# A change to a kernel

A Trainium2 kernel in raw Bass. Each change is traced through the code before it is run; then its result is given, and at the end why.

## The inputs

From the reference program:

~~~python
kernel_name = 'mk_xattn_ffn_d4_seqx_r8_a8e6a6'
~~~

The reference program's inputs, by name, type and shape:

~~~text
x: float32 [4, 512, 128]
ctx_1024: float32 [4, 77, 128]
mask_1xSxS2_ff0: float32 [1, 512, 77]
mask_BxSxS2_bk0: bool [4, 512, 77]
L0_xattn_fm_w: float32 [8, 8]
L0_xattn_fm_b: float32 [8]
L0_xattn_fc_w: float32 [128, 256]
L0_xattn_fc_b: float32 [128]
L0_ffn_Wg: float32 [128, 8]
L0_ffn_Ws1: float32 [128, 256]
L0_ffn_Ws3: float32 [128, 256]
L0_ffn_Ws2: float32 [256, 128]
L0_ffn_We1: float32 [8, 128, 256]
L0_ffn_We3: float32 [8, 128, 256]
L0_ffn_We2: float32 [8, 256, 128]
L1_xattn_Wq: float32 [128, 128]
L1_xattn_bq: float32 [128]
L1_xattn_Wk: float32 [128, 128]
L1_xattn_bk: float32 [128]
L1_xattn_Wv: float32 [128, 128]
L1_xattn_bv: float32 [128]
L1_xattn_Wo: float32 [128, 128]
L1_xattn_bo: float32 [128]
L1_ffn_gate_w: float32 [8, 128]
L1_ffn_gate_b: float32 [8]
L1_ffn_w1: float32 [8, 128, 512]
L1_ffn_b1: float32 [8, 512]
L1_ffn_w2: float32 [8, 512, 128]
L1_ffn_b2: float32 [8, 128]
L2_xattn_kernel_q: float32 [1, 1, 128, 128]
L2_xattn_kernel_k: float32 [1, 1, 128, 128]
L2_xattn_kernel_v: float32 [1, 1, 128, 128]
L2_xattn_bias_q: float32 [128]
L2_xattn_bias_k: float32 [128]
L2_xattn_bias_v: float32 [128]
L2_ffn_W1: float32 [512, 128]
L2_ffn_b1: float32 [512]
L2_ffn_W2: float32 [128, 512]
L2_ffn_b2: float32 [128]
L2_ffn_scale: float32 []
L3_xattn_Wq: float32 [128, 128]
L3_xattn_Wkv: float32 [128, 256]
L3_xattn_Wproj: float32 [128, 128]
L3_xattn_bproj: float32 [128]
L3_ffn_ln1_g: float32 [128]
L3_ffn_ln1_b: float32 [128]
L3_ffn_ln2_g: float32 [128]
L3_ffn_ln2_b: float32 [128]
L3_ffn_wq: float32 [128, 128]
L3_ffn_bq: float32 [128]
L3_ffn_wk: float32 [128, 128]
L3_ffn_bk: float32 [128]
L3_ffn_wv: float32 [128, 128]
L3_ffn_bv: float32 [128]
L3_ffn_wo: float32 [128, 128]
L3_ffn_bo: float32 [128]
L3_ffn_gate_w: float32 [128, 8]
L3_ffn_gate_b: float32 [8]
L3_ffn_w1: float32 [8, 128, 512]
L3_ffn_b1: float32 [8, 512]
L3_ffn_w2: float32 [8, 512, 128]
L3_ffn_b2: float32 [8, 128]
~~~

## The kernel

This version passes the check below. Parts that the changes do not touch are left out, as marked.

~~~python
from contextlib import ExitStack
from itertools import islice
import numpy as np
import concourse.bass as bass
from concourse import mybir
F32 = mybir.dt.float32
F32R = mybir.dt.float32r
BF16 = mybir.dt.bfloat16
U8 = mybir.dt.uint8
I32 = mybir.dt.int32
ALU = mybir.AluOpType
ACT = mybir.ActivationFunctionType
AX = mybir.AxisListType.X
NB, S, D, NK, NH = 4, 512, 128, 77, 16
NKP = NK + 1
CK = NB * NKP
# ... lines 17 to 44 left out
    def wait_ge(self, sem, value):
        if value and self.met.get(sem.name, 0) < value:
            self.met[sem.name] = value
            self.e.wait_ge(sem, value)
# ... lines 49 to 56 left out
class Banks:
# ... lines 58 to 62 left out
    def only(self, places, paired=False):
# ... lines 64 to 68 left out
    def take_at(self, k, signal, *key):
        free = self.ends.get(k)
        self.ends[k] = (signal, key)
        self.place[signal, key] = k
        return free[0].at(*free[1]) if free else (None, 0)
    def take(self, signal, *key):
# ... lines 75 to 78 left out
        return k, self.take_at(k, signal, *key)
    def take_pair(self, signal, *key):
        k = [k for k in self.order if k ^ 1 in self.order][0] & 6
        self.order = [x for x in self.order if x & 6 != k] + [k, k + 1]
        frees = [self.take_at(k + n, signal, *key) for n in (1, 0)]
        return k, frees
    def of(self, signal, *key):
        return self.place.get((signal, key), 0)
# ... lines 87 to 114 left out
def program(nc, A, out):
    with ExitStack() as ctx:
# ... lines 117 to 122 left out
        def mm(e, o, l, r, first=True, last=True):
            return e.matmul(o, l, r, start=first, stop=last, skip_group_check=True)
        PS = ctx.enter_context(nc.psum_tensor("PS", [128, 8, 512], F32))
        X = sb("X", NB * 512)
# ... lines 127 to 143 left out
        HT = sb("HT", 2 * 512)
# ... lines 145 to 149 left out
        ident = sb("ident", 128)
# ... lines 151 to 180 left out
        Hv = [Ht[:, 0:512], Ht[:, 512:1024], None]
        HTv = [HT[:, 0:512], HT[:, 512:1024]]
# ... lines 183 to 260 left out
        class Att:
            def __init__(self, vd, scale, wq, wk, wv, wo, bq, bk, bv, n0, ready, expo=False, mask=False):
                self.vd, self.scale, self.nq = vd, scale, vd // 8
                self.wq, self.wk, self.wv, self.wo, self.bq, self.bk, self.bv = wq, wk, wv, wo, bq, bk, bv
# ... lines 265 to 277 left out
        class Self:
            vd, scale, ready = 8, r8, "l3s"
            wq, wk, wv, wo = w4[:, 0:128], w4[:, 128:256], w4[:, 256:384], one(w4[:, 384:512])
# ... lines 281 to 312 left out
        turned, projected, raw, mxT = signal("turned"), signal("projected"), signal("raw"), signal("mxT")
# ... lines 314 to 317 left out
        hT, qact, kact, kcA, expd, xone = signal("hT"), signal("qact"), signal("kact"), signal("kcA"), signal("expd"), signal("xone")
# ... lines 319 to 322 left out
        rmax, mtc, vprep, otc, den_, onorm, resid = (signal("rmax"), signal("mtc"), signal("vprep"), signal("otc"), signal("den"),
                                                     signal("onorm"), signal("resid"))
# ... lines 325 to 328 left out
        banks = Banks(range(8))
# ... lines 330 to 340 left out
        def h_free(i):
# ... lines 342 to 351 left out
            return projected.at(j, att[kind].nq - 1)
# ... lines 353 to 362 left out
            return finT.at(23, 3) if s >= 2 else scored.at(22, 3, 3)
        def ks_free(s):
            return scored.at("s", s - 3, 3, 1) if s >= 3 else scored.at(23, 3, 3)
        def half(j):
            return slice(64 * (j // 2), 64 * (j // 2) + 64)
        before = {2: 0, 3: 1, 8: 2, 9: 3, 10: 8, 11: 9, 20: 10, 21: 11, 22: 20, 23: 21}
        def mx_free(key):
            return mxT.at(before[key[0]]) if key[0] in before else init.at("mxc")
        def rt_free(key):
            if key[0] == "r":
                return route_.at("p0", 1, "slot", 2 + key[1]) if key[1] < 2 else route_.at("r", key[1] - 2, "w")
            if key[0] == "r3":
                return onorm.at(22 + key[1], 3) if key[1] < 2 else route_.at("p3", 0, "slot", key[1] - 2)
            i = key[0]
            if i < 8:
                return route_.at("p0", 0, "slot", i - 6) if i >= 6 else (None, 0)
            return route_.at("r", i - 18, "w") if i < 22 else onorm.at(i - 2, 3)
        def ot_free(key):
            if key[0] == "s":
                return finT.at(*(("s", key[1] // 4) if key[1] >= 0 else (22,)), 3)
            i = key[0]
            if i in before:
                return e0.at("d", 2 * NT0 - 1) if i == 8 else q0o[1][1].all() if i == 9 else finT.at(before[i], 3)
            return ld["zero0"].all() if i == 0 else xl[3].all() if i == 20 else (None, 0)
        def oc_free(key):
            if key[0] == "s":
                return outp.at(*(("s", key[1] - 1) if key[1] else (23,)))
            i = key[0]
            return vprep.at("l0", 3) if i == 0 else capU.at(7, 3) if i == 20 else outp.at(3 if i == 8 else i - 1)
        def tensor(e, w):
            def turn(i):
                k, free = banks.take(hT, i)
                w.wait_ge(*free)
                w.wait_ge(*normed.at(i))
                w.wait_ge(*ld["c"].all())
                H = H0[units[i][1]] if units[i][0] == "l0f" else Hv[i % 2]
                for t in range(4):
                    m = e.transpose(PS[:, k, 128 * t:128 * t + 128], H[:, 128 * t:128 * t + 128], ident[:, :])
                m.then_inc(*turned(i))
                banks.hold(k)
                yield
                banks.free(k)
                yield
            def norm(i):
                return none()
            def prepare(a):
                w.wait_ge(*ld[a.ready].all())
                w.wait_ge(*ld["ctx"].all())
                if a.expo:
                    w.wait_ge(*init.at("blk"))
                for c in range(a.nq):
                    k, free = banks.take(kact, a.n0, c)
                    w.wait_ge(*free)
                    mm(e, PS[:, k, 0:CK], a.wk[:, c, :], CT[:, :]).then_inc(*kproj(a.n0, c))
                    banks.hold(k)
                    yield
                    banks.free(k)
                yield
                n = NH * a.vd
                if a.expo:
                    w.wait_ge(*init.at("wvp"))
                for b in range(NB):
                    k, free = banks.take(vprep, a.ready, b)
                    w.wait_ge(*free)
                    mm(e, PS[0:NK, k, 0:n], CT[:, NKP * b:NKP * b + NK], a.wv).then_inc(*vproj(a.ready, b))
                    banks.hold(k)
                    yield
                    banks.free(k)
            def front(i):
                kind, b = units[i]
                if kind == "l2x":
                    yield from turn(i)
                    yield from l2x_front(i)
                elif kind == "l2f":
                    yield from turn(i)
                    yield from l2f_front(i)
                else:
                    yield from cross_front(i)
# ... lines 441 to 458 stand in the diff
                a, Q = att[kind], queries_at(i)
                rn = 4 // a.nq
                w.wait_ge(*kcA.at(a.n0, a.nq - 1))
                w.wait_ge(*kcD.at(a.n0, a.nq - 1))
                w.wait_ge(*qact.at(i, a.nq - 1))
                for t in range(4):
                    for c in range(a.nq):
                        for j in range(4):
                            if c == 0:
                                w.wait_ge(*banks.take_at(j, rmax, i, t))
                            m = mm(e, PS[:, j, 308 // a.nq * c:308 // a.nq * (c + 1)], Q[32 * j:32 * j + 32, c, 128 * t:128 * t + 128],
                                   a.km[32 * j:32 * j + 32, b, rn * c:rn * c + rn, :], True, not a.mask)
                    if a.mask:
                        w.wait_ge(*masks.at("l3x"))
                        for j in range(4):
                            m = mm(e, PS[:, j, 0:308], mkb[0:NK, 512 * b + 128 * t:512 * b + 128 * t + 128], negI[0:NK, 0:308], False, True)
                    m.then_inc(*raw(i, t))
                    yield
                w.wait_ge(*banks.take_at(3, mtc, i))
                w.wait_ge(*rmax.at(i, "all"))
                for t in range(4):
                    m = e.transpose(PS[:, 3, 128 * t:128 * t + 128], MXc[i % 2][:, t, :].bitcast(F32), ident[:, :])
                m.then_inc(*mxT(i))
                yield
            def back(i):
                kind, b = units[i]
                if kind == "l2x":
                    yield from l2x_back(i)
                elif kind == "l2f":
                    yield from l2f_back(i)
                else:
                    yield from cross_back(i)
            def values(i, r):
                a, b = att[units[i][0]], units[i][1]
                w.wait_ge(*banks.take_at(0, otc, i, r))
                w.wait_ge(*vprep.at(a.ready, 3))
                if a.expo:
                    w.wait_ge(*vact.at(3))
                w.wait_ge(*expd.at(i, r, 3))
                for j in range(4):
                    m = mm(e, PS[32 * j:32 * j + 32, 0, :], vall[0:NK, b, 4 * r + j, :], slot[aslots.of(weighed, i, r, j)][0:NK, :])
                m.then_inc(*weighed(i, r))
                for j in range(4):
                    weighed.also(i, r, j)
            def cross_back(i):
                kind, b = units[i]
                a, Q = att[kind], queries_at(i)
                w.wait_ge(*mtc.at(i))
                w.wait_ge(*init.at("sel"))
                for r in range(4):
                    for j in range(4):
                        w.wait_ge(*banks.take_at(4 + j, expd, i, r, j))
                        mm(e, PS[0:NK, 4 + j, :], a.km[32 * j:32 * j + 32, b, r, :], Q[32 * j:32 * j + 32, r * a.nq // 4, :], True, False)
                    for j in range(4):
                        m = mm(e, PS[0:NK, 4 + j, :], SEL[32 * j:32 * j + 32, r, 0:NK], MTc[i % 2][32 * j:32 * j + 32, :], False, not a.mask)
                        if not a.mask:
                            m.then_inc(*scored(i, r, j))
                    if a.mask:
                        for j in range(4):
                            m = mm(e, PS[0:NK, 4 + j, :], negI[0:NK, 0:NK], mkb[0:NK, 512 * b:512 * b + 512], False, True)
                            m.then_inc(*scored(i, r, j))
                    yield
                    if r:
                        values(i, r - 1)
                        yield
            def finish(a, key, fixed):
                nc2 = NH * a.vd // 128
                for j in range(4):
                    k, free = (2 + j % 2, banks.take_at(2 + j % 2, onorm, *key, j)) if fixed else banks.take(onorm, *key, j)
                    w.wait_ge(*free)
                    w.wait_ge(*(ots if key[0] == "s" else otc).at(*key, 3))
                    for hg in range(4):
                        m = e.transpose(PS[:, k, 128 * hg:128 * hg + 128], outputs_at(key, hg)[:, 128 * j:128 * j + 128], ident[:, :])
                    m.then_inc(*finT(*key, j))
                    yield
                for c in range(nc2):
                    k, free = (2 + c, banks.take_at(2 + c, oc, *key, c)) if fixed else banks.take(oc, *key, c)
                    w.wait_ge(*free)
                    for j in range(4):
                        w.wait_ge(*onorm.at(*key, j))
                        m = e.transpose(PS[:, k, 128 * j:128 * j + 128], ON[:, 256 * j + 128 * c:256 * j + 128 * c + 128], ident[:, :])
                    m.then_inc(*finN(*key, c))
                    yield
                k, free = (2, banks.take_at(2, resid, *key)) if fixed else banks.take(resid, *key)
# ... lines 543 to 556 left out
            def gate(b):
# ... lines 558 to 561 left out
                w.wait_ge(*hT.at(i))
                w.wait_ge(*ld["c2"].all())
                for t in range(4):
                    m = mm(e, PS[:, k, 8 * t:8 * t + 8], HTv[i % 2][:, 128 * t:128 * t + 128], gates[:, 0:8])
# ... lines 566 to 574 left out
                R = rt[:, 512 * (i % 2):512 * (i % 2) + 448]
# ... lines 576 to 581 left out
            def shared(b):
                i = 4 + b
                w.wait_ge(*ld["l0f"].all())
                for c in range(2):
                    for u in range(2):
                        k, free = banks.take(*((glu, i, c) if u else (silu, i, c)))
                        w.wait_ge(*free)
                        w.wait_ge(*hT.at(i))
                        mm(e, PS[:, k, :], W13[:, 8, 256 * u + 128 * c:256 * u + 128 * c + 128], HTv[i % 2]).then_inc(*up0(i, c, u))
# ... lines 591 to 612 left out
            def experts0():
                reg = {}
                def turn0(q):
# ... lines 616 to 619 left out
                    for t in range(n):
                        m = e.transpose(PS[:, k, 128 * t:128 * t + 128], raws0[q % 2][:, 128 * t:128 * t + 128], ident[:, :])
# ... lines 622 to 635 left out
                def middle(i):
# ... lines 637 to 639 left out
                    for c in range(2):
                        m = e.transpose(PS[:, k, 128 * c:128 * c + 128], hid0[i % 3][:, 128 * c:128 * c + 128], ident[:, :])
                    m.then_inc(*e0("m", i))
                    yield
                def down(i):
                    q, t = tiles0[i]
                    k = 6 + q % 2
                    if t == 0:
                        w.wait_ge(*banks.take_at(k, d0e if q % 2 else a0e, "o", q))
# ... lines 649 to 657 left out
            def route(b):
# ... lines 659 to 662 left out
                for t in range(4):
                    m = e.transpose(PS[:, k, 128 * t:128 * t + 128], row1[b % 2][:, t, 0:128], ident[:, :])
# ... lines 665 to 678 left out
                R = rt[:, 512 * (b % 2):512 * (b % 2) + 512]
# ... lines 680 to 682 left out
            def capacity():
                w.wait_ge(*ld["l1f"].all())
                def turn1(x):
# ... lines 686 to 688 left out
                    for n, (s, c) in enumerate(CP):
                        m = e.transpose(PS[:, k, s:s + c], raws1[x % R1][0:c, n, 0:128], ident[0:c, 0:c])
# ... lines 691 to 729 left out
            def l2x_front(i):
                k, free = banks.take(act2, i, "q")
                w.wait_ge(*free)
                w.wait_ge(*hT.at(i))
                mm(e, PS[:, k, :], S2v[:, 0:128], HTv[i % 2]).then_inc(*pe2(i, "q"))
                yield
            def l2x_back(i):
# ... lines 737 to 747 left out
                P = slot[aslots.of(pe2, i, "o")]
                for t in range(4):
                    m = mm(e, PS[:, k, 128 * t:128 * t + 128], P[0:NK, 128 * t:128 * t + 128], VP[0:NK, 128 * b:128 * b + 128])
# ... lines 751 to 771 left out
            def l2f_back(i):
                par = i % 2
                w1, w2 = W1x[:, 512 * par:512 * par + 512], W2x[:, 512 * par:512 * par + 512]
                for c in range(4):
                    k, free = banks.take(act2, i, "up", c)
                    w.wait_ge(*free)
                    w.wait_ge(*hT.at(i))
                    w.wait_ge(*dve2.at(i, "w1"))
                    mm(e, PS[:, k, :], w1[:, 128 * c:128 * c + 128], HTv[par]).then_inc(*pe2(i, "up", c))
# ... lines 781 to 795 left out
            def self_norms(b):
                par = b % 2
                yield from idle(8)
                k, free = banks.take(hT, "s", b)
                w.wait_ge(*free)
                w.wait_ge(*normed.at("s", b))
                for t in range(4):
                    m = e.transpose(PS[:, k, 128 * t:128 * t + 128], Hv[par][:, 128 * t:128 * t + 128], ident[:, :])
# ... lines 804 to 810 left out
                w.wait_ge(*hT.at("s", b))
                w.wait_ge(*ld["l3s"].all())
                for c in range(4):
                    m = mm(e, PS[:, k, 128 * c:128 * c + 128], HTv[par][:, 128 * c:128 * c + 128], a4.wv)
# ... lines 815 to 818 left out
                for n, wt in enumerate((a4.wq, a4.wk)):
                    k, free = banks.take(qsplit, "n", b, n)
                    w.wait_ge(*free)
                    mm(e, PS[:, k, :], wt, HTv[par]).then_inc(*projected("n", b, n))
                    yield
            def first(s):
                b, g = s // 4, s % 4
                w.wait_ge(*pinit.at("sel"))
                for n, (N, done) in enumerate(((QN[b % 2], qact), (KNv[b % 2], kact))):
# ... lines 828 to 831 left out
                    mm(e, PS[:, k, :], SELm[:, 2 * n + 1, g, :], N[1], False, True).then_inc(*(kproj if n else projected)("s", s))
                    yield from idle(3 if n else 2)
            def second(s):
                Q, K = QS[s % 3], KS[s % 3]
                w.wait_ge(*qact.at("s", s))
# ... lines 837 to 846 left out
            def maxima(s):
# ... lines 848 to 850 left out
                e.transpose(PS[0:16, k, 0:128], MXs[s % 2].bitcast(F32), ident[:, :]).then_inc(*mxT("s", s))
# ... lines 852 to 864 left out
            def fourth(s):
                b, g, par = s // 4, s % 4, s // 4 % 2
                vv = V4[par].rearrange("p (c h k) -> p c h k", c=4, h=16)
                w.wait_ge(*banks.take_at(7, ots, "s", b, g))
# ... lines 869 to 884 left out
            def route3(b):
# ... lines 886 to 889 left out
                for t in range(4):
                    m = e.transpose(PS[:, k, 128 * t:128 * t + 128], row3[b % 2][:, t, 0:128], ident[:, :])
# ... lines 892 to 906 left out
                R = rt[:, 512 * (b % 2):512 * (b % 2) + 512]
# ... lines 908 to 917 left out
                for t in range(4):
                    m = e.transpose(PS[0:8, k, 128 * t:128 * t + 128], R[:, 112 + 8 + 8 * t:112 + 16 + 8 * t], ident[:, :])
# ... lines 920 to 943 left out
            def experts3():
                reg = {}
                w.wait_ge(*ld["l3f"].all())
                def turn3(q):
# ... lines 948 to 950 left out
                    for t in range(quads3[q][2]):
                        m = e.transpose(PS[:, k, 128 * t:128 * t + 128], raws3[q % 4][:, t, 0:128], ident[:, :])
# ... lines 953 to 966 left out
                def middle(i):
# ... lines 968 to 970 left out
                    for c in range(4):
                        m = e.transpose(PS[:, k, 128 * c:128 * c + 128], slot[i % 3][:, 128 * c:128 * c + 128], ident[:, :])
                    m.then_inc(*e3("m", i))
                    yield
                def down(i):
                    k, free = banks.take(resid, "out", i)
                    w.wait_ge(*free)
                    w.wait_ge(*(a3e if i % 2 else d3e).at("m", i))
                    for c in range(4):
                        m = mm(e, PS[:, k, 0:128], slot[3 + i % 3][:, 128 * c:128 * c + 128],
                               RA[:, bass.ds(reg[i] * 512 + (4096 + 128 * c), 128)], c == 0, c == 3)
                    m.then_inc(*e3("d", i))
                    yield
                yield from steps3(up, turn3, middle, down)
            def hook(name, places=()):
                if name == "banks":
                    banks.only(places)
                elif name == "self":
                    banks.only(range(7), True)
                elif name == "experts3":
                    banks.only(range(8))
            order(norm, ahead, front, back, tail, prepare, route, capacity, l2_prepare, self_norms, first, second, maxima, third, fourth, tail4,
                  route3, place3, experts3, gate, shared, place0, experts0, gather0, hook)
        def scalar(e, w):
            def turn(i):
                yield
                w.wait_ge(*turned.at(i))
                w.wait_ge(*h_free(i))
                e.activation(HTv[i % 2], PS[:, banks.of(hT, i), :], ACT.Copy).then_inc(*hT(i))
                yield
            def norm(i):
                return none()
            def prepare(a):
                for c in range(a.nq):
                    yield
                    P = PS[:, banks.of(kact, a.n0, c), 0:CK].rearrange("p (b k) -> p b k", b=4)
                    w.wait_ge(*kproj.at(a.n0, c))
                    if a.n0:
                        w.wait_ge(*kcA.at(a.n0 - 1, 0))
                        w.wait_ge(*kcD.at(a.n0 - 1, 0))
                    if a.expo:
                        w.wait_ge(*init.at("bq"))
                        e.activation(EK[c], P, ACT.Exp, bias=a.bk, scale=1.0).then_inc(*kact(a.n0, c))
                    elif a.bk is None:
                        e.activation(EK[c], P, ACT.Copy).then_inc(*kact(a.n0, c))
                    else:
                        w.wait_ge(*ld["cb"].all())
                        e.activation(EK[c], P, ACT.Identity, bias=a.bk, scale=1.0).then_inc(*kact(a.n0, c))
                    w.wait_ge(*kact.at(a.n0, c))
                    w.wait_ge(*ld["c"].all())
                    if a.n0 == 2:
                        w.wait_ge(*scored.at(3, 3, 3))
                    for r in range(1, 4 // a.nq, 2):
                        r += c * 4 // a.nq
                        m = e.activation(a.km[:, :, r, :], EK[c][:, :, 0:NK], ACT.Copy, scale=a.rows[r])
                    m.then_inc(*kcA(a.n0, c))
                yield
                for b in range(NB):
                    yield
                    if a.expo:
                        n = NH * a.vd
                        w.wait_ge(*vprep.at(a.ready, b))
                        E = slot[8 + b % 2]
                        e.activation(vall[0:NK, b, :, 0:a.vd], E[0:NK, 0:n].rearrange("p (h c) -> p h c", c=a.vd), ACT.Exp).then_inc(*vact(b))
            def front(i):
                kind, b = units[i]
                if kind not in att:
                    yield from turn(i)
                if kind == "l2x":
                    yield
                    w.wait_ge(*pe2.at(i, "q"))
                    w.wait_ge(*(pe2.at(i - 2, "s") if i >= 14 else capD.at(7)))
                    e.activation(QP[:, 512 * (i % 2):512 * (i % 2) + 512], PS[:, banks.of(act2, i, "q"), :], ACT.Relu,
                                 bias=cols[:, 10:11], scale=1.0).then_inc(*act2(i, "q"))
                elif kind == "l2f":
                    yield from idle(4)
                else:
                    yield from cross_front(i)
            def ahead(i):
                kind, b = units[i]
                a, Q = att[kind], queries_at(i)
                w.wait_ge(*turned.at(i))
                w.wait_ge(*h_free(i))
                e.activation(HTv[i % 2], PS[:, 1, :], ACT.Copy).then_inc(*hT(i))
                yield
                for c in range(a.nq):
                    P = PS[:, 1 - c, :]
                    w.wait_ge(*projected.at(i, c))
                    w.wait_ge(*q_free((i,), 0))
                    if a.expo:
                        w.wait_ge(*init.at("bq"))
                        e.activation(Q[:, c, :], P, ACT.Exp, bias=a.bq, scale=1.0).then_inc(*qact(i, c))
                    elif a.bq is None:
                        e.activation(Q[:, c, :], P, ACT.Copy).then_inc(*qact(i, c))
                    else:
                        w.wait_ge(*ld["cb"].all())
                        e.activation(Q[:, c, :], P, ACT.Identity, bias=a.bq, scale=1.0).then_inc(*qact(i, c))
                    yield
            def cross_front(i):
                a = att[units[i][0]]
                yield from idle(4)
                if a.mask:
                    w.wait_ge(*rmax.at(i, "all"))
                    w.wait_ge(*rt_free((i,)))
                    X1 = rt[:, 512 * (i % 2):512 * (i % 2) + 64].rearrange("p (t r i) -> p t i r", t=4, r=4)
                    for s in range(4):
                        m = e.activation(X1[:, s], MXc[i % 2][:, s, :].rearrange("p (i c) -> p i c", i=4)[:, :, 0:4].bitcast(F32), ACT.Exp,
                                         bias=0.0, scale=-a.scale)
                    m.then_inc(*xone(i))
                yield
            def back(i):
                kind, b = units[i]
                if kind == "l2x":
                    yield
                    s, free = aslots.take(pe2, i, "o")
                    w.wait_ge(*free)
                    w.wait_ge(*pe2.at(i, "s"))
                    e.activation(slot[s][0:NK, :], PS[0:NK, banks.of(act2, i, "s"), :], ACT.Relu, bias=0.0,
                                 scale=1.0 / float(np.sqrt(np.float32(128)))).then_inc(*act2(i, "s"))
                    yield from idle(2)
                elif kind == "l2f":
                    for c in range(4):
                        s, free = aslots.take(pe2, i, "down", c)
                        w.wait_ge(*free)
                        w.wait_ge(*pe2.at(i, "up", c))
                        e.activation(slot[s], PS[:, banks.of(act2, i, "up", c), :], ACT.Gelu, bias=cols[:, 13 + c:14 + c],
                                     scale=1.0).then_inc(*act2(i, "up", c))
                        yield
                    yield
                else:
                    yield from cross_back(i)
            def cross_back(i):
                a = att[units[i][0]]
                for r in range(4):
                    for j in range(4):
                        s, free = aslots.take(weighed, i, r, j)
                        w.wait_ge(*free)
                        w.wait_ge(*scored.at(i, r, j))
                        e.activation(slot[s][0:NK, :], PS[0:NK, 4 + j, :], ACT.Exp, bias=0.0, scale=a.scale).then_inc(*expd(i, r, j))
                    yield
                    if r:
                        yield
            def finish(a, key):
                nc2 = NH * a.vd // 128
                yield from idle(4)
                for c in range(nc2):
                    w.wait_ge(*finN.at(*key, c))
                    w.wait_ge(*oc_free(key))
                    e.activation(OC[:, 512 * c:512 * c + 512], PS[:, banks.of(oc, *key, c), :], ACT.Copy).then_inc(*oc(*key, c))
                    yield
                yield
            def tail(i):
                kind, b = units[i]
                if kind in att:
                    yield
                    yield from finish(att[kind], (i,))
            def gate(b):
                i = 4 + b
                yield from turn(i)
                yield from idle(14)
                gv = rt[:, 512 * (i % 2) + 384:512 * (i % 2) + 392]
                w.wait_ge(*route_.at(i, 15))
                e.activation(gv, gv, ACT.Exp, bias=0.0, scale=-1.0).then_inc(*aroute(i))
                yield
                yield
            def shared(b):
                i = 4 + b
                for c in range(2):
                    s, free = aslots.take(down0, i, c)
# ... lines 1140 to 1146 left out
            def experts0():
                def turn0(q):
# ... lines 1149 to 1152 left out
                    e.activation(xts0[q % 2][:, 0:128 * n], PS[:, banks.of(a0e, "x", q), 0:128 * n], ACT.Copy).then_inc(*a0e("x", q))
# ... lines 1154 to 1158 left out
                def middle(i):
                    if i % 2:
                        w.wait_ge(*e0.at("m", i))
                        w.wait_ge(*(e0.at("d", i - 3) if i >= 3 else finT.at(2, 3)))
                        e.activation(hidT0[i % 3], PS[:, banks.of(a0e, "m", i), 0:256], ACT.Copy).then_inc(*a0e("m", i))
                    yield
                def down(i):
# ... lines 1166 to 1168 left out
                    if t == n - 1 and q % 2 == 0:
                        w.wait_ge(*e0.at("d", i))
                        w.wait_ge(*o0_free(q))
                        e.activation(res0[q % 2][:, 0:128 * n], PS[:, 6, 0:128 * n], ACT.Copy).then_inc(*a0e("o", q))
# ... lines 1173 to 1175 left out
            def route(b):
# ... lines 1177 to 1179 left out
                e.activation(T1, PS[:, banks.of(aroute, b, "T"), :], ACT.Copy).then_inc(*aroute(b, "T"))
# ... lines 1181 to 1185 left out
            def capacity():
                def up(x):
                    for c in range(4):
                        if c % 2 == 0:
                            P = slot[(4 * x + c) % 8]
# ... lines 1191 to 1193 left out
                            e.activation(P[:, 0:CAP], PS[:, banks.of(capA, "m", x, c), 0:CAP], ACT.Relu,
# ... lines 1195 to 1211 left out
            def self_norms(b):
                yield from idle(9)
                w.wait_ge(*turned.at("s", b))
                w.wait_ge(*(projected.at("n", b - 2, 1) if b >= 2 else projected.at(22 + b, 0)))
                w.wait_ge(*ld["cb"].all())
                e.activation(HTv[b % 2], PS[:, banks.of(hT, "s", b), :], ACT.Identity, bias=cols[:, 26:27],
                             scale=cols[:, 25:26]).then_inc(*hT("s", b))
                yield from idle(2)
                for n, (N, bias_) in enumerate(((QN[b % 2], a4.bq), (KNv[b % 2], a4.bk))):
                    w.wait_ge(*projected.at("n", b, n))
# ... lines 1222 to 1224 left out
                    elif b >= 2:
                        w.wait_ge(*(kproj if n else projected).at("s", 4 * b - 5))
                    e.activation(N[0], PS[:, banks.of(qsplit, "n", b, n), :], ACT.Identity, bias=bias_, scale=1.0).then_inc(*qact("n", b, n))
                    yield
            def first(s):
                yield
                w.wait_ge(*projected.at("s", s))
                w.wait_ge(*qs_free(s))
                e.activation(QS[s % 3], PS[:, banks.of(qact, "s", s), :], ACT.Copy).then_inc(*qact("s", s))
# ... lines 1234 to 1242 left out
            def maxima(s):
                w.wait_ge(*mxT.at("s", s))
                w.wait_ge(*(mq[s % 2].at("s", s - 2) if s >= 2 else scored.at(23, 3, 3)))
                e.activation(MTs[s % 2][0:16, :], PS[0:16, banks.of(mts, "s", s), 0:128], ACT.Copy).then_inc(*mts("s", s))
# ... lines 1247 to 1257 left out
            def fourth(s):
# ... lines 1259 to 1262 left out
                e.activation(outputs_at(("s", b), g), PS[:, 7, :], ACT.Copy).then_inc(*ots("s", b, g))
# ... lines 1264 to 1266 left out
            def route3(b):
# ... lines 1268 to 1276 left out
                e.activation(pick3[b][0:8, :], PS[0:8, banks.of(a3e, b, "w"), :], ACT.Copy).then_inc(*a3e(b, "w"))
# ... lines 1278 to 1280 left out
            def experts3():
# ... lines 1282 to 1288 left out
                def up(i):
                    if i % 2 == 0:
                        w.wait_ge(*e3.at("u", i))
                        w.wait_ge(*p3_free("m", i))
                        e.activation(slot[i % 3], PS[:, banks.of(a3e, "u", i), :], ACT.Copy).then_inc(*a3e("u", i))
# ... lines 1294 to 1309 left out
        def vector(e, w):
# ... lines 1311 to 1333 left out
            def norm(i):
# ... lines 1335 to 1339 left out
                yield from layernorm(Xb[b], H0[b] if kind == "l0f" else Hv[i % 2], i % 2, (i,), x_at(i), own_free(i))
            def prepare(a):
# ... lines 1342 to 1358 left out
                for b in range(NB):
# ... lines 1360 to 1369 left out
                    elif a.bv is None:
# ... lines 1371 to 1375 left out
            def front(i):
# ... lines 1377 to 1381 left out
                elif kind == "l2f":
# ... lines 1383 to 1425 left out
            def back(i):
                kind, b = units[i]
                if kind == "l2x":
                    yield
                    P = slot[aslots.of(pe2, i, "o")]
                    w.wait_ge(*act2.at(i, "s"))
                    w.wait_ge(*ld["l2m"].all())
                    e.tensor_tensor(P[0:NK, :], P[0:NK, :], mkf[0:NK, :], ALU.add).then_inc(*dve2(i, "s"))
# ... lines 1434 to 1436 left out
                elif kind == "l2f":
# ... lines 1438 to 1457 left out
            def finish(a, key, par, dst, row, x1=None):
                vd, nc2 = a.vd, NH * a.vd // 128
                for j in range(4):
                    O = PS[:, banks.of(onorm, *key, j), :].rearrange("p (h c) -> p h c", c=32)
                    R = den[:, 64 * par + 16 * j:64 * par + 16 * j + 16]
# ... lines 1463 to 1510 left out
            def gate(b):
# ... lines 1512 to 1514 left out
                R = rt[:, 512 * (i % 2):512 * (i % 2) + 448]
# ... lines 1516 to 1556 left out
            def shared(b):
                i = 4 + b
                for c in range(2):
                    P = slot[aslots.of(down0, i, c)]
                    w.wait_ge(*silu.at(i, c))
                    w.wait_ge(*up0.at(i, c, 1))
                    e.tensor_tensor(P, P, PS[:, banks.of(glu, i, c), :], ALU.mult).then_inc(*glu(i, c))
# ... lines 1564 to 1567 left out
            def place0(g):
# ... lines 1569 to 1588 left out
                for b in (2 * g, 2 * g + 1):
                    R = rt[:, 512 * (b % 2):512 * (b % 2) + 448]
                    C, P = R[:, 32:64], R[:, 312:376].rearrange("p (a x) -> p a x", a=2)
# ... lines 1592 to 1596 left out
                    e.tensor_tensor(P, picks, C.rearrange("p (o x) -> p o x", o=1).broadcast_to((128, 2, 32)), ALU.mult).then_inc(*route_(*key, 7, b))
# ... lines 1598 to 1611 left out
            def experts0():
                def turn0(q):
                    yield
                def up(i):
                    w.wait_ge(*a0e.at("s", i))
                    P = hid0[i % 3]
                    e.tensor_tensor(P, P, PS[:, banks.of(d0e, "h", i), 256:512], ALU.mult).then_inc(*d0e("h", i))
# ... lines 1619 to 1647 left out
            def route(b):
# ... lines 1649 to 1657 left out
                R = rt[:, 512 * (b % 2):512 * (b % 2) + 448]
# ... lines 1659 to 1753 left out
            def self_norms(b):
# ... lines 1755 to 1757 left out
                yield from layernorm(Yb[b], Hv[par], par, ("s", b), normed.at("y", b), turned.at("s", b - 2) if b >= 2 else turned.at(22 + b))
# ... lines 1759 to 1768 left out
                for n, (N, bias_) in enumerate(((QN[b % 2], a4.bq), (KNv[b % 2], a4.bk))):
                    w.wait_ge(*qact.at("n", b, n))
# ... lines 1771 to 1792 left out
            def route3(b):
                key = ("r3", b)
                R = rt[:, 512 * (b % 2):512 * (b % 2) + 448]
# ... lines 1796 to 1823 left out
            def place3(g):
# ... lines 1825 to 1846 left out
                for b in (2 * g, 2 * g + 1):
                    R = rt[:, 512 * (b % 2):512 * (b % 2) + 448]
# ... lines 1849 to 1916 left out
            def hook(name, *a):
                if name == "masks":
                    w.wait_ge(*ld["l2"].all())
                    e.tensor_copy(mkb[0:NK, :], mk8[0:NK, :])
                    i3 = ident[0:NK, 0:NK].rearrange("p (o k) -> p o k", o=1).broadcast_to((NK, 4, NK))
                    e.tensor_scalar(negI[0:NK, 0:4 * NK].rearrange("p (h k) -> p h k", h=4), i3, -BIG, None, ALU.mult).then_inc(*masks("l3x"))
                elif name == "l3x1":
# ... lines 1924 to 1929 left out
                elif name == "self":
# ... lines 1931 to 2069 left out
        def sync(e, w):
            def load(name, dst, src):
                e.dma_start(dst, src).then_inc(*ld[name]())
            def front(i):
# ... lines 2074 to 2076 left out
                if kind == "l2f":
# ... lines 2078 to 2080 left out
                    e.dma_start(lt.rearrange("o (t d) -> o t d", t=16), Hv[i % 2][1:17, 0:128]).then_inc(*lq[i % 2](i))
                    yield from idle(4)
                elif kind == "l2x":
# ... lines 2084 to 2158 left out
            def hook(name, *a):
# ... lines 2160 to 2162 left out
                elif name == "l1x0":
# ... lines 2164 to 2176 left out
                elif name == "l1x":
                    w.wait_ge(*outp.at(11))
                    load("l1b", b2r, A["l1_b2r"])
                elif name == "capacity":
# ... lines 2181 to 2185 left out
                elif name == "l2m":
                    w.wait_ge(*capD.at(7))
                    load("l2m", mkf[0:NK, :], A["mfT"])
                elif name == "l3x1":
# ... lines 2190 to 2200 left out
            load("c", ident[:, :], A["c_ident"])
            load("l0b", OC[0:NK, 0:512], A["fm_br"])
            for b in range(1, NB):
                x_in(b)
            load("c2", tri[:, :], A["c_tri"])
            load("c2", rev[:, :], A["c_rev"])
            load("c2", gates[:, :].rearrange("p (l e) -> p l e", l=3), A["gates"].rearrange("l p e -> p l e"))
            load("rb", bias[:, 0:1024].rearrange("p (r d) -> p r d", r=8), A["rows"].rearrange("r p d -> p r d"))
            load("cb", cols[:, 2:40], A["colb"])
            load("rb", rt[:, 960:976], A["gateb"])
            load("l0f", W13, A["l0_w13"].rearrange("e p n -> p e n"))
            load("l0f", W2m, A["l0_w2"].rearrange("e (c p) n -> p e c n", p=128))
            load("l1", S1[:, 0:512], A["l1_w"])
            load("l2", mk8[0:NK, :], A["mbT"])
            load("l2", b1t[:, :], A["b1"])
            load("l2", b2t[0:8, :], A["b2"])
            load("c2", off1[:, :], A["c_off"])
            load("c0", C0, A["c_0"])
            w.wait_ge(*init.at("ot"))
            for i in range(2):
                z = d0[i].rearrange("(p t) d -> p (t d)", p=128)
                load("zero0", z[:, 0:2048], OT[:, 0:2048])
                load("zero0", z[:, 2048:128 * NT0], OT[:, 0:128 * NT0 - 2048])
            w.wait_ge(*ld["zero0"].all())
            for i in range(2):
                z, z0 = d3[i].rearrange("(p t) d -> p (t d)", p=128), d0[i].rearrange("(p t) d -> p (t d)", p=128)
                load("zero3", z[:, 0:128 * NT0], z0)
                load("zero3", z[:, 128 * NT0:ROW * NT], z0[:, 0:ROW * NT - 128 * NT0])
            load("zero", dbuf.rearrange("(p t) d -> p (t d)", p=128), A["c_fill"])
            order(nothing, nothing, front, nothing, nothing, nothing, route, capacity, nothing, nothing, nothing, nothing, maxima, nothing, nothing,
                  nothing, nothing, nothing, experts3, nothing, nothing, nothing, experts0, nothing, hook)
            for q in fin:
                w.wait_ge(*q.all())
        def p3_free(step, i):
            return e3.at(step, i - 3) if i >= 3 else weighed.at("s", 15, 3)
        def x3_free(q):
            return e3.at("u", tiles3.index((q - 2, quads3[q - 2][2] - 1))) if q >= 2 else kproj.at("s", 15)
        def raw3_free(q):
            if q >= 4:
                return resid.at("o", q - 4)
            return (weighed.at("s", 11, 3), kproj.at("s", 15), scored.at("s", 15, 3, 1), scored.at("s", 15, 3, 1))[q]
        def o3_free(q):
            return fin[q % 2].at(q - 2, quads3[q - 2][2] - 1) if q >= 2 else weighed.at("s", 15, 3)
        def o0_free(q):
            return q0o[(q - 2) // Q0][q % 2].at(q - 2) if q >= 2 else finT.at(3, 3)
        def steps0(up, turn0, middle, down):
            yield from turn0(0)
            for i in range(2 * NT0 + 2):
                if i < 2 * NT0:
                    yield from up(i)
                    q, t = tiles0[i]
                    if t == 1 and q + 1 < len(quads0):
                        yield from turn0(q + 1)
                if 0 <= i - 1 < 2 * NT0:
                    yield from middle(i - 1)
                if 0 <= i - 2:
                    yield from down(i - 2)
        def place_at(i):
            return sum(1 for _ in islice(tiles0, i)) + sum(1 for q, t in tiles0[:i] if t == 1 and q + 1 < len(quads0)) + 1 + max(i - 1, 0) + max(i - 2, 0)
        def steps3(up, turn3, middle, down):
            yield from turn3(0)
            for i in range(2 * NT + 2):
                if i < 2 * NT:
                    yield from up(i)
                    q, t = tiles3[i]
                    if t == (2 if q == Q3 - 1 else 1) and q + 1 < len(quads3):
                        yield from turn3(q + 1)
                if 0 <= i - 1 < 2 * NT:
                    yield from middle(i - 1)
                if 0 <= i - 2:
                    yield from down(i - 2)
        def order(norm, ahead, front, back, tail, prepare, route, capacity, l2_prepare, self_norms, first, second, maxima, third, fourth, tail4,
                  route3, place3, experts3, gate, shared, place0, experts0, gather0, hook):
            FRONT = {"l2x": 3, "l2f": 6}
            BACK = {"l2x": 3, "l2f": 5}
            RING = {8: [4, 5], 9: [1], 12: range(8), 20: [4, 5, 6, 7], 21: [1]}
            def cross(i):
                return 0 <= i < 24 and units[i][0] in att
            def run(i, *more, norm_at=(0.1, 0.3, 0.32, 0.5, 0.55), ahead_at=(0.62, 0.82, 0.89)):
# ... lines 2280 to 2285 stand in the diff
                if i < 24:
                    streams.append((front(i), [0.03, 0.25, 0.5, 0.75, 0.95] if cross(i) else FRONT[units[i][0]]))
                if cross(i - 1) and i != 12:
                    streams.append((back(i - 1), [0.06, 0.31, 0.38, 0.56, 0.63, 0.81, 0.84]))
                elif i not in (0, 8, 12):
                    n = BACK[units[i - 1][0]]
                    streams.append((back(i - 1), 2 * n, 0.05) if i == 20 else (back(i - 1), [0.2, 0.45, 0.87, 1.2]) if n == 3 else (back(i - 1), n, 0.2))
                if cross(i - 2) and i not in (12, 13):
                    two = att[units[i - 2][0]].nq == 2
                    if 10 <= i <= 12:
                        at = [0.12, 0.15, 0.2, 0.32, 0.34, 0.4] + ([0.41, 0.46] if two else [0.46])
                    else:
                        at = [0.12, 0.4, 0.44, 0.66, 0.7, 0.86] + ([0.9, 0.97] if two else [0.97])
                    streams.append((tail(i - 2), at))
                if i < 23 and i != 11:
                    streams.append((norm(i + 1), list(norm_at)))
                    if cross(i + 1) and not i + 1 in (8, 20):
                        streams.append((ahead(i + 1), list(ahead_at)))
                weave(*streams, *more)
            weave((prepare(a0), 7), (norm(0), 5))
            for i in range(4):
                run(i)
            gate_at = lambda t, n=1.0: [t + n * x for x in (0.0, 0.04, 0.14, 0.17, 0.18, 0.19, 0.2, 0.21, 0.22, 0.23, 0.24, 0.25, 0.26, 0.27, 0.28,
                                                            0.29, 0.48, 0.52)]
            hook("banks", [1])
            weave((back(3), [0.06, 0.31, 0.38, 0.56, 0.63, 0.81, 0.88]), (tail(2), [0.12] + [0.4 + 0.07 * n for n in range(8)]),
                  (norm(5), [0.01, 0.06, 0.07, 0.2, 0.25]), (gate(0), gate_at(0.03, 0.9)), (gate(1), gate_at(0.51, 0.85)))
            hook("l0f0")
            hook("banks", [1, 4, 5, 6, 7])
            weave((place0(0), [0.0, 0.02, 0.06, 0.1, 0.12, 0.13, 0.2, 0.27, 0.34, 0.41, 0.48, 0.52, 0.54]),
                  (tail(3), [0.04 + 0.05 * n for n in range(9)]), (norm(6), [0.03, 0.06, 0.065, 0.18, 0.2]), (gate(2), gate_at(0.35)),
                  (shared(0), [0.05, 0.12, 0.22]), (shared(1), [0.28, 0.38, 0.6]), (norm(7), [0.52, 0.55, 0.56, 0.75, 0.78]))
            tiles = experts0()
            part = lambda a, b: (islice(tiles, place_at(b) - place_at(a) if b < 2 * NT0 else None), place_at(b) - place_at(a))
            hook("banks", range(6))
            weave(part(0, 23), (gate(3), gate_at(0.02, 0.3)), (shared(2), [0.25, 0.28, 0.36]), (shared(3), [0.6, 0.65, 0.75]),
                  (place0(1), [0.22, 0.24, 0.26, 0.28, 0.3] + [0.31 + 0.05 * n for n in range(8)]))
            second_rows = gather0(1)
            weave(part(23, 36), (gather0(0), [0.2, 0.25, 0.3, 0.35, 0.8]), (prepare(a1), 6),
                  (islice(second_rows, 4), [0.45, 0.5, 0.55, 0.9]), (norm(8), [0.81, 0.84, 0.85, 0.97, 0.98]))
            run(8, part(36, 46), (second_rows, [0.28, 0.3]), norm_at=(0.32, 0.37, 0.38, 0.56, 0.6))
            run(9, (gather0(2), [0.01, 0.02, 0.03, 0.04, 0.76]), (gather0(3), [0.06, 0.07, 0.86, 0.87, 0.99]),
                norm_at=(0.77, 0.78, 0.8, 0.89, 0.9), ahead_at=(0.96, 0.98))
            hook("l1x0")
            routes = [route(b) for b in range(3)]
            route_end = [0.04, 0.05, 0.08, 0.13, 0.14, 0.16, 0.205, 0.21, 0.22, 0.23]
            run(10, (islice(routes[0], 10), [0.51, 0.56, 0.61, 0.66, 0.71, 0.865, 0.9, 0.92, 0.94, 0.96]))
            run(11, (routes[0], route_end), (islice(routes[1], 10), [0.51, 0.56, 0.61, 0.66, 0.71, 0.82, 0.87, 0.9, 0.93, 0.96]))
            weave((back(11), [0.06, 0.31, 0.38, 0.56, 0.63, 0.81, 0.88]), (tail(10), [0.05 * n for n in range(9)]), (routes[1], route_end),
                  (routes[2], 20, 0.47), (tail(11), [0.92 + 0.02 * n for n in range(9)]), (route(3), 20, 1.05))
            hook("banks", range(8))
            hook("l1x")
            hook("masks")
            weave((prepare(a3), 6))
            weave((capacity(), 1))
            hook("capacity")
            hook("l2m")
            weave((l2_prepare(), 6))
            weave((norm(12), 6))
            for i in range(12, 24):
                run(i)
                hook({21: "l3x1"}.get(i, ""))
            weave((back(23), [0.06, 0.31, 0.38, 0.56, 0.63, 0.81, 0.88]), (tail(22), [0.05 * n for n in range(9)]), (self_norms(0), 20))
            hook("self")
            scores, values = {}, {}
            for i in range(19):
                b, g = i // 4, i % 4
                streams = []
                if i < 16:
                    streams.append((first(i), [0.31, 0.345, 0.43, 0.475, 0.6]))
                if 1 <= i <= 16:
                    streams.append((second(i - 1), [0.125 * n for n in range(8)]))
                if 2 <= i <= 17:
                    streams.append((maxima(i - 2), [0.08]))
                    scores[i], values[i] = third(i - 2), fourth(i - 2)
                    streams.append((islice(scores[i], 5), [0.395 + 0.125 * n for n in range(5)]))
                    streams.append((islice(values[i], 3), [0.675, 0.8, 0.925]))
                if i >= 3:
# ... lines 2364 to 2393 left out
        for engine in (tensor, scalar, vector, gpsimd, sync):
# ... lines 2395 to 2418 left out
def kernel(**inputs):
# ... lines 2420 to 2423 left out
    I = {k: _np.asarray(v) for k, v in inputs.items()}
# ... lines 2425 to 2449 left out
    C = {
# ... lines 2451 to 2501 left out
~~~

## The check

Each version is built for the chip and then run in the instruction-level simulator with its race detector on. The run must end, and the outputs must be finite and agree with the reference within bounds. A version can fail by a data race, a semaphore race, a deadlock, NaN or inf, wrong values, a read of memory that it has not written, or a refusal by the build. The simulator fills memory that was never written with NaN and refuses most reads of bytes that still belong to an earlier tile.

## Change 1, to the kernel above

~~~diff
--- before.py
+++ after.py
@@ -441,18 +441,19 @@
             def ahead(i):
                 kind, b = units[i]
                 a = att[kind]
-                w.wait_ge(*banks.take_at(1, hT, i))
+                k = 5 if i in (1, 21) else 1
+                w.wait_ge(*banks.take_at(k, hT, i))
                 w.wait_ge(*normed.at(i))
                 w.wait_ge(*ld["c"].all())
                 for t in range(4):
-                    m = e.transpose(PS[:, 1, 128 * t:128 * t + 128], Hv[i % 2][:, 128 * t:128 * t + 128], ident[:, :])
+                    m = e.transpose(PS[:, k, 128 * t:128 * t + 128], Hv[i % 2][:, 128 * t:128 * t + 128], ident[:, :])
                 m.then_inc(*turned(i))
                 yield
                 for c in range(a.nq):
-                    w.wait_ge(*banks.take_at(1 - c, qact, i, c))
+                    w.wait_ge(*banks.take_at(k - c, qact, i, c))
                     w.wait_ge(*hT.at(i))
                     w.wait_ge(*ld[a.ready].all())
-                    mm(e, PS[:, 1 - c, :], a.wq[:, c, :], HTv[i % 2]).then_inc(*projected(i, c))
+                    mm(e, PS[:, k - c, :], a.wq[:, c, :], HTv[i % 2]).then_inc(*projected(i, c))
                     yield
             def cross_front(i):
                 kind, b = units[i]
@@ -2280,6 +2281,10 @@
                 if i in RING:
                     hook("banks", RING[i])
                 first = i in (0, 8, 12, 20)
+                if i == 0:
+                    norm_at, ahead_at = (0.04, 0.06, 0.08, 0.26, 0.28), (0.52, 0.77, 0.79)
+                elif i == 20:
+                    norm_at, ahead_at = (0.06, 0.08, 0.1, 0.26, 0.28), (0.36, 0.46)
                 streams = []
                 if cross(i) and first:
                     streams.append((ahead(i), [0.0, 0.01, 0.02]))
~~~

### Trace

1. The hunks in order.
 - Hunk 1, tensor `ahead(i)`: `k = 5 if i in (1, 21) else 1`. The claim for `hT`, the four transposes, the `qact` claims and the projection matmuls move from banks 1 and `1 - c` to banks `k` and `k - c`. For i = 1 and 21 that is bank 5, then 5 and (if `nq` is 2) 4.
 - Hunk 2, `run`: for i == 0, `norm_at` and `ahead_at` become (0.04, 0.06, 0.08, 0.26, 0.28) and (0.52, 0.77, 0.79). For i == 20 they become (0.06, ..., 0.28) and (0.36, 0.46). Only the weave positions of `norm(i + 1)` and `ahead(i + 1)` change. No semaphore, shape or buffer is added.

2. Which calls take k = 5. In `run(0)`, `cross(i + 1)` holds and 1 is not in (8, 20), so `ahead(1)` is streamed. `run(20)` streams `ahead(21)` likewise, unit 21 being an l3 cross unit. Every other `ahead` keeps banks 1 and 0. `ahead(0)` takes `hT` in bank 1, then `qact` in bank 1 and, with nq = 2, bank 0.

3. Are banks 5 and 4 free on the tensor side in `run(0)`? `take_at(5, hT, 1)` returns the previous claim on bank 5, if any, and `w.wait_ge` waits for it. `run(0)` has no `back` stream, since i is 0, and `front(0)` uses banks 0 to 3 only. The first claim of banks 4 to 7 by `cross_back(0)` is in `run(1)`, and it waits through `take_at(4 + j, expd, ...)` for `hT`/`qact` of unit 1. The tensor-side bookkeeping therefore closes.

4. Operands. `PS[:, 5, 128 * t:...]` spans 512 fp32 columns in one bank across four transposes, and each matmul writes one 2 KiB bank. Both are legal. The weave lists keep three positions for i = 0, and two for i = 20; a unit has 1 + nq yields. Nothing in the printed lines of `weave` shows how a shorter list is treated, as that code is left out. Scheduling differences cannot be settled there.

5. Who reads the moved banks? The consumer is scalar `ahead(i)`, which the diff does not touch:
 `w.wait_ge(*turned.at(i))`, `e.activation(HTv[i % 2], PS[:, 1, :], ACT.Copy).then_inc(*hT(i))`, then `P = PS[:, 1 - c, :]` followed by an activation into `Q[:, c, :]`.
 Other scalar code uses `banks.of(...)`; this function has literal 1 and `1 - c`. For i = 1 the transposed data is in bank 5 and scalar reads bank 1. The question is what bank 1 holds and whether anything orders this read.

6. Hand run of tensor in `run(0)`. `front(0)` is cross, at positions [0.03, 0.25, 0.5, 0.75, 0.95]; `ahead(1)` is at 0.52, 0.77, 0.79.
 - 0.03: raw(0,0) into banks 0..3, columns 0:308.
 - 0.25: raw(0,1), after rmax(0,0) in those banks.
 - 0.5: raw(0,2), after rmax(0,1).
 - 0.52: transposes of unit 1 into bank 5, `turned(1)`.
 - 0.75: raw(0,3) into banks 0..3.
 - 0.77 and 0.79: projections into bank 5 and, if nq is 2, bank 4.
 The exact interleave depends on `weave`, but these positions put the transposes between raw(0,2) and raw(0,3).

7. Does raw(0,3) wait for scalar's read of bank 1? Its wait is `w.wait_ge(*banks.take_at(j, rmax, i, t))`. For j = 1, t = 3, the earlier owner of bank 1 is (rmax, 0, 2), so the wait is for vector's maximum of raw(0,2). Before the change `ahead(1)` claimed bank 1 itself, so the next `take_at(1, ...)` returned an `hT` or `qact` claim and held the write for scalar. That claim now sits on bank 5. The other waits of `cross_front(0)` ahead of raw(0,3) are `kcA`, `kcD` and `qact` of unit 0, all before t = 0. The tensor wait on `hT.at(1)` comes in the second step of `ahead(1)`, at 0.77, after raw(0,3) at 0.75. Nothing makes raw(0,3) wait for scalar's copy.

8. Does scalar's read wait for raw(0,3)? Scalar waits only for `turned(1)` and `h_free(1)`. `turned(1)` is raised by the last transpose, which precedes raw(0,3) in the tensor queue. `h_free(1)` has its body left out, but it guards the HT buffer for unit 1, and an `hT` copy that waited for raw(0,3) would not be implied by that. The scalar read of `PS[:, 1, :]`, all 512 columns, and the tensor write of `PS[:, 1, 0:308]` are unordered in both directions and overlap in bytes.

9. Second conflict on the same bank. After raw(0,2), vector reduces bank 1 for `rmax(0,2)`. Scalar's copy waits for no `rmax`, so the two may read bank 1 on the same partitions together. The Trainium skill's PSUM page states that two engines on one bank and quadrant at once raise `PSUM_COLLISION`, reads against reads included.

10. Could the read be of unwritten memory instead? `ahead(0)` wrote the whole of bank 1 by transposes and by the c = 0 projection, 512 columns, and raw(0,t) overwrote 0:308. All columns hold finite data, so NaN from unwritten PSUM does not arise at this read.

11. Could it hang? Every counter still rises: `turned(1)`, `hT(1)`, `projected(1, c)` and `qact(1, c)` are issued by the same instructions as before. At the 20/21 boundary the ring is [4, 5, 6, 7], used by `back(19)`, and `take_at(5, hT, 21)` waits for whatever owned bank 5 last. Part of `l2f_back` is left out, so this cannot be traced fully, but it lies far after unit 1.

12. Values, should the run go on. HTv[1] receives raw scores of unit 0 plus stale projection columns instead of the transposed normalised activations. Q for unit 1 is then copied from bank 1 after `projected(1,0)`, again not bank 5. Batch 1's attention would be built on unrelated numbers. The same happens for unit 21. So wrong values are certain.

13. Weighing. The tensor half of `ahead` moved to bank 5 while the scalar half still names bank 1. This produces an unordered scalar read against tensor's raw(0,3) write in `run(0)`, with a vector read on the same bank beside it. The race detector meets that early in the run. Wrong values follow from the same cause. A hang at unit 21 is possible but unsupported. The forecast is a data race on PSUM bank 1.

Verdict before the run: it fails with a data race (chance of passing: 2 in 100).

### Result

The version failed with a data race.

~~~text
PsumBankConflict: PSUM bank conflict (core 0): Activation READ(PS) and the earlier DVE READ(PS) both use PSUM bank 1, partitions 0-31, and nothing orders them: the earlier instruction is DVE instruction #50 and engine Activation is only synchronized with DVE instructions through #49.
Prior Instruction I-2625 : DVE TensorReduce wait:S[raw]>=3 out=[dt.float32r@KB_set+3744:[[6144, 128], [32, 4], [1, 4]]] in=[dt.float32@PS_set:[[4096, 128], [512, 4], [77, 4], [1, 77]]] op=AluOpType.max axis=AxisListType.X  update:S[rmax]++1
Current Instruction I-1035 : ACT Activation wait:S[turned]>=2 out=[dt.float32@HT_set+512:[[1024, 128], [1, 512]]] in=[dt.float32@PS_set+512:[[4096, 128], [1, 512]], 0, 1, 0] func=ActivationFunctionType.Copy  update:S[hT]++1
~~~

## Trying a fix

Steps 5 and 9 found it. The Activation read at `PS_set+512` behind `turned>=2` is scalar `ahead(1)` with its literal bank 1. The earlier DVE read behind `raw>=3` is the maximum of raw(0,2). Both scalar reads must follow the claimed banks.

~~~diff
--- before.py
+++ after.py
@@ -1053,8 +1053,8 @@
                 w.wait_ge(*turned.at(i))
                 w.wait_ge(*h_free(i))
-                e.activation(HTv[i % 2], PS[:, 1, :], ACT.Copy).then_inc(*hT(i))
+                e.activation(HTv[i % 2], PS[:, banks.of(hT, i), :], ACT.Copy).then_inc(*hT(i))
                 yield
                 for c in range(a.nq):
-                    P = PS[:, 1 - c, :]
+                    P = PS[:, banks.of(qact, i, c), :]
                     w.wait_ge(*projected.at(i, c))
                     w.wait_ge(*q_free((i,), 0))
~~~

`take_at` records each bank under the keys `hT, i` and `qact, i, c`, so the scalar reads land where tensor wrote and `turned` or `projected` orders them. No count or buffer grows. What remains is unit 21: its claims on bank 5, and 4 if `nq` is 2, meet the ring [4, 5, 6, 7] of `back(19)`, whose accumulation lines are partly left out, and the shorter weave list. Both are likely sound, so a pass is expected. Chance of passing: 88 in 100.

The patched version passed the check.

The pass confirms that no race, deadlock or wrong value remains in the check, units 1 and 21 included; the patched version was not run on a chip. The patch cures the fault and adds no wait: scalar reads the banks that tensor claimed, and the whole change stays. No run tested the `qact` hunk alone. The forecast's doubts over bank 4 and `back(19)` rested on left-out lines. The printed code shows no other place to mend.

## Why change 1 failed

A reader in another queue must name the bank that its producer filled, because the claim protects that bank only. Before the change `take_at(1, hT, i)` made tensor wait for the last maximum taken from bank 1, so `turned(1)` also told scalar that this maximum was done. The claim on bank 5 carries no such order for bank 1.

The Trainium skill's PSUM page says that colliding readers mostly get wrong data. On a chip the collision would occur if the two reads overlap in time, and scalar would use the wrong bank's values in any case.

The trace in hindsight. The forecast of a data race on bank 1 was right. What decided it holds: the literal banks in scalar `ahead` in step 5, and scalar's copy beside vector's reduce in step 9. Step 5 is wrong in one remark, that other scalar code uses `banks.of(...)`: scalar `cross_back` reads `PS[0:NK, 4 + j, :]`, `fourth` reads `PS[:, 7, :]` and `down` of `experts0` reads `PS[:, 6, 0:128 * n]`. The change moves none of those claims, so the forecast does not depend on that remark.

Step 13 ranked scalar against tensor's raw(0,3) write first; the reported pair is the two reads, and the message does not report the tensor pair. Step 7 gave the lost protection only for the later tensor write; the same claim also ordered vector's reduce before scalar's copy.

Steps 6 and 7 rested on the left-out `weave`, and step 8 on the left-out body of `h_free`. The message confirms the missing vector ordering. The hang that step 11 left open at unit 21 did not occur in the patched version. The wrong values of step 12 were never reached in the failing run; the patched version's values agree with the reference.

To carry over. When one engine's half of a shared step moves to another PSUM bank, check that every other engine's half names the same bank, and which earlier reader of the old bank the moved claim used to wait for.
